# A change to a kernel

A Trainium2 kernel in raw Bass. Each change is traced through the code before it is run; then its result is given, and at the end why.

## The inputs

From the reference program:

~~~python
kernel_name = 'mk_seq_postln_d1_jaxref_r4_94e149'
~~~

The reference program's inputs, by name, type and shape:

~~~text
L0_attn_x: float32 [16, 1024, 256]
L0_attn_qW: float32 [4, 64, 64]
L0_attn_qb: float32 [4, 64]
L0_attn_kW: float32 [4, 64, 64]
L0_attn_kb: float32 [4, 64]
L0_attn_vW: float32 [4, 64, 64]
L0_attn_vb: float32 [4, 64]
L0_attn_oW: float32 [4, 64, 64]
L0_attn_ob: float32 [4, 64]
L0_attn_J: float32 [256]
L0_ffn_router_w: float32 [16, 256]
L0_ffn_correction_bias: float32 [16]
L0_ffn_gate_w: float32 [16, 256, 64]
L0_ffn_up_w: float32 [16, 256, 64]
L0_ffn_down_w: float32 [16, 64, 256]
L0_ffn_shared_gate_w: float32 [512, 256]
L0_ffn_shared_up_w: float32 [512, 256]
L0_ffn_shared_down_w: float32 [256, 512]
~~~

## The kernel

This version passes the check below. Parts that the changes do not touch are left out, as marked.

~~~python
from contextlib import ExitStack
import concourse.bass as bass
import numpy as np
from concourse import mybir
ALU = mybir.AluOpType
ACT = mybir.ActivationFunctionType
F32 = mybir.dt.float32
F16 = mybir.dt.float16
BF16 = mybir.dt.bfloat16
AX = mybir.AxisListType.X
P = 128
B, T, D = 16, 1024, 256
HEADS, DH, COMP = 16, 16, 64
NHG = 4
ST = T // P
QS = 256.0
SIGN = {(1, 0): -1.0, (2, 0): -1.0, (3, 0): -1.0, (2, 1): -1.0, (3, 2): -1.0, (1, 3): -1.0}
NTOK = B * T
TB = 512
NTB = NTOK // TB
SUB = TB // P
E, EH, HS = 16, 64, 512
# ... lines 23 to 25 left out
XS = 256.0
RSQRT = ("x", "half", "y0", "u1", "v1", "y1", "u2", "v2", "y2", "u3", "v3", "y3")
def rsqrt(dve, V, S, rnd, last, y, x, u, eps, scale):
    def step(ins):
        ins.then_inc(S.sem, 1)
    I32 = mybir.dt.int32
    S.wait(dve, rnd, last)
    step(V.tensor_scalar(u, x, eps, scale, ALU.add, ALU.mult))
    S.wait(dve, rnd, "x")
    step(V.tensor_scalar(y.bitcast(I32), u.bitcast(I32), 1, None, ALU.logical_shift_right))
    S.wait(dve, rnd, "half")
    step(V.tensor_scalar(y.bitcast(I32), y.bitcast(I32), -1.0, float(0x5f3759df), ALU.mult, ALU.add))
    for n in (1, 2, 3):
        S.wait(dve, rnd, f"y{n - 1}")
        step(V.tensor_tensor(x, y, y, ALU.mult))
        S.wait(dve, rnd, f"u{n}")
        step(V.scalar_tensor_tensor(out=x, in0=x, scalar=-0.5, in1=u, op0=ALU.mult, op1=ALU.mult))
        S.wait(dve, rnd, f"v{n}")
        step(V.scalar_tensor_tensor(out=y, in0=x, scalar=1.5, in1=y, op0=ALU.add, op1=ALU.mult))
class Steps:
    def __init__(self, sem, names):
        self.sem, self.at, self.n = sem, {s: i + 1 for i, s in enumerate(names)}, len(names)
    def wait(self, eng, rnd, step):
        eng.wait_ge(self.sem, rnd * self.n + self.at[step])
# ... lines 50 to 56 left out
def attention(nc, x, qW, qb, kW, kb, vW, vb, oW, ob, J, x1):
    xrows = x.rearrange("b t d -> (b t) d")
    with ExitStack() as ctx:
        def sb(name, shape, dt=F32):
            return ctx.enter_context(nc.sbuf_tensor(name, shape, dt))
        def sem(name):
            return ctx.enter_context(nc.semaphore(name))
        qk = sb("qk", [P, 2, 2, HEADS // 2, T], F16)
        vall = sb("v_all", [P, 2, ST, D])
        vstat = sb("v_stat", [P, ST, 4, 2, DH])
        prob = sb("prob", [P, 8, T])
        osb = sb("osb", [P, T])
        onorm = sb("o_norm", [P, T])
        rden = sb("rden", [P, 2, 16])
# ... lines 71 to 78 stand in the diff
        qkn = sb("qkn", [P, 2, 4, COMP])
        n2 = sb("n2", [P, 2, COMP])
# ... lines 81 to 87 stand in the diff
        bqkv = sb("bqkv", [P, 3, D])
        bo = sb("bo", [P, D])
        id32 = sb("id32", [P, P])
        jt = sb("jt", [P, 4])
        st6 = sb("st6", [P, ST, 6])
        mv = sb("mv", [P, ST, 2])
        rstd = sb("rstd", [P, ST])
        ru = sb("ru", [P, ST])
        spare = sb("spare", [P, 1])
        pspare = sb("pspare", [P, ST])
        base = prob[:, 0:3, :].rearrange("p a b -> p (a b)")
        wbase = base[:, 0:768].rearrange("p (m w o) -> p m w o", m=3, w=4)
        wobase = base[:, 768:1024].rearrange("p (w o) -> p w o", w=4)
        bbase = base[:, 1024:2048].rearrange("p (m w o) -> p m w o", m=4, w=4)
# ... lines 102 to 112 stand in the diff
        pool_setup = sem("pool_setup")
        dve_setup = sem("dve_setup")
        act_setup = sem("act_setup")
        w_max = sem("w_max")
        x_loaded = sem("x_loaded")
        y_loaded = sem("y_loaded")
        y_biased = sem("y_biased")
        x1_stored = sem("x1_stored")
        scores_done = sem("scores_done")
        exp_done = sem("exp_done")
        pv_done = sem("pv_done")
        v_staged = sem("v_staged")
# ... lines 125 to 141 stand in the diff
        def each_iteration(eng, prologue, body, tail, batch_end=lambda b, par: None):
            def batch(b, par, edge):
                for hg in range(NHG):
                    body(b * 4 + hg, hg, b, par, edge)
                batch_end(b, par)
            prologue()
            batch(0, 0, "first")
# ... lines 149 to 151 left out
            batch(B - 3, 1, "")
            batch(B - 2, 0, "last but one")
            batch(B - 1, 1, "last")
            tail()
        def products(hg, b, edge):
            if edge == "first" and hg < 2:
                return None, None
# ... lines 159 to 167 stand in the diff
            def load_x(w):
                if not (isinstance(w, int) and w == 0):
                    PL_X.wait(sp, w - 1, "lo")
                sp.dma_start(xt[:], xrows[bass.ds(w * 2 * P, 2 * P), :].rearrange("(k p) d -> p k d", p=P)).then_inc(x_loaded, 16)
            def turn_x(w, k):
# ... lines 173 to 182 stand in the diff
                sp.dma_start_transpose(qk[:, par, :, :, s * P:s * P + P].rearrange("p m a t -> p (m a) t"),
                                       parts[:, k].rearrange("p m h s d -> p (m h s d)")).then_inc(turned[k], 16)
            def prologue():
                load_x(0)
                for m, v in enumerate((qb, kb, vb, ob)):
                    sp.dma_start(bbase[:, m], v.partition_broadcast(P)).then_inc(w_loaded, 16)
                for j in range(4):
                    for second in range(2):
                        r = 32 * j + DH * second
                        sp.dma_start(wobase[r:r + DH], oW[:, DH * j:DH * j + DH].rearrange("w d o -> d w o")).then_inc(wo_loaded, 16)
# ... lines 193 to 198 left out
            def body(g, hg, b, par, edge):
# ... lines 200 to 203 left out
                if hg == 0:
                    if edge != "first":
                        sp.wait_ge(x1_stored, b * 16)
                    sp.dma_start(ysb[:, par], token_tiles(xrows, b)).then_inc(y_loaded, 16)
# ... lines 208 to 212 left out
            def store(b, par):
                DV_LN.wait(sp, b, f"out{ST - 1}")
                sp.dma_start(token_tiles(x1, b), ysb[:, par]).then_inc(x1_stored, 16)
            def batch_end(b, par):
                if isinstance(b, int) and b == 0:
                    sp.sem_inc(x1_stored, 16)
                else:
                    store(b - 1, 1 - par)
            def tail():
                store(B - 1, 1)
                sp.wait_ge(x1_stored, 16 * (B + 1))
            each_iteration(sp, prologue, body, tail, batch_end)
        @block.gpsimd
        def _(pool):
            link, count = small_math(pool, nc, pool_setup)
            link(nc.gpsimd.memset(id32[:], 0.0))
            link(nc.gpsimd.affine_select(out=id32[:], in_=id32[:], compare_op=ALU.not_equal, fill=1.0, base=0,
# ... lines 230 to 243 stand in the diff
            split_x(1, 1)
            link(nc.gpsimd.memset(rows4[:], 1.0))
            link(nc.gpsimd.affine_select(out=rows4[:], in_=rows4[:], compare_op=ALU.is_ge, fill=0.0, base=0,
                                         pattern=[[-32, 4]], channel_multiplier=1))
            link(nc.gpsimd.affine_select(out=rows4[:], in_=rows4[:], compare_op=ALU.is_ge, fill=0.0, base=DH - 1,
                                         pattern=[[32, 4]], channel_multiplier=-1))
            link(nc.gpsimd.tensor_tensor(rows4[:, 0:2], rows4[:, 0:2], rows4[:, 2:4], ALU.add))
# ... lines 251 to 254 left out
            pool.wait_ge(w_loaded, 16 * NW)
            pool.wait_ge(wo_loaded, 16 * 8)
            for i in range(4):
                for o in range(4):
                    minus = (i, o) in SIGN
                    cols = slice(o * COMP, o * COMP + COMP)
# ... lines 261 to 264 left out
                    if i == 0:
                        nc.gpsimd.tensor_copy(bo[:, cols], src).then_inc(pool_setup, 1)
                    else:
                        nc.gpsimd.tensor_tensor(bo[:, cols], bo[:, cols], src, ALU.subtract if minus else ALU.add).then_inc(pool_setup, 1)
# ... lines 269 to 275 left out
            pool.wait_ge(dve_setup, DVE_SETUP)
            def stage_v(g, hg, par, s, first):
                if not first:
                    pool.wait_ge(pv_done, (g - 1) * 2 * ST + 2 * s + 2)
# ... lines 280 to 282 left out
            def body(g, hg, b, par, edge):
                if hg == 0:
                    DV_V.wait(pool, b * ST + ST - 1, "v")
# ... lines 286 to 289 left out
                if hg == 0:
                    pool.wait_ge(y_loaded, b * 16 + 16)
                    for s in range(ST):
                        nc.gpsimd.tensor_tensor(ysb[:, par, s], ysb[:, par, s], bo[:], ALU.add).then_inc(y_biased, 1)
            each_iteration(pool, lambda: None, body, lambda: None)
        @block.scalar
        def _(act):
            for m, w in enumerate((qW, kW, vW)):
                for half in range(2):
                    act.dma_start(wbase[64 * half:64 * half + 64, m], w.rearrange("w d o -> d w o")).then_inc(w_loaded, 16)
            act.wait_ge(dve_setup, J_REDUCED)
# ... lines 301 to 306 stand in the diff
                    if n % 2 == 0 and not (hg == 0 and edge == "first" and n < 8):
                        act.wait_ge(pv_done, g * 2 * ST + n // 2 - 3)
                    if hg == 0 and edge == "first" and n == 0:
                        act.wait_ge(pool_setup, POOL_SETUP)
                    nc.scalar.activation(prob[:, n % 8, :], psS[:, n % 2, :], ACT.Exp,
                                         scale=DH ** -0.5 / (QS * QS)).then_inc(exp_done, 1)
            each_iteration(act, lambda: None, body, lambda: None)
        @block.vector
        def _(dve):
# ... lines 316 to 325 left out
            def step(S, ins):
                ins.then_inc(S.sem, 1)
# ... lines 328 to 337 left out
            def unscale_of_x(w, k):
                DV_S.wait(dve, w, "pow")
                step(DV_S, V.tensor_scalar(xun[:, k], xpow[:, k], wun[:, 0:1], None, ALU.mult))
                step(DV_S, V.tensor_scalar(xunv[:, k], xpow[:, k], wunv[:, 0:1], None, ALU.mult))
            scale_of_x(0, 0)
            V.memset(vstat[:], 1.0).then_inc(dve_setup, 1)
            c[0] += 1
            dve.wait_ge(act_setup, 1)
            link(V.tensor_reduce(jt[:, 0:1], jk, AX, ALU.add))
# ... lines 347 to 357 stand in the diff
                    else:
# ... lines 359 to 368 stand in the diff
            link(V.tensor_scalar(ones, ones, ec, None, ALU.mult))
            dve.wait_ge(w_max, 2)
            link(V.tensor_scalar(wun[:], wall[:], 1e-15, 2.0 ** -10, ALU.max, ALU.mult))
            link(V.tensor_scalar(wun[:].bitcast(mybir.dt.int32), wun[:].bitcast(mybir.dt.int32), 0x7f800000, None, ALU.bitwise_and))
            link(V.reciprocal(wpow[:], wun[:]))
            link(V.tensor_scalar(hi, flat, wpow[:, 0:1], None, ALU.mult))
            link(V.scalar_tensor_tensor(out=lo, in0=flat, scalar=wpow[:, 0:1], in1=hi, op0=ALU.mult, op1=ALU.subtract))
            link(V.tensor_tensor(wunv[:], wun[:], ec, ALU.mult))
            assert c[0] == DVE_SETUP, c[0]
            dve.sem_inc(proj_added, 1)
            unscale_of_x(0, 0)
# ... lines 380 to 395 stand in the diff
                step(S, V.tensor_tensor(qkn[:], qkb[:], qkb[:], ALU.mult))
                S.wait(dve, u, "sq")
                step(S, V.tensor_tensor(qkn[:, :, 0:2], qkn[:, :, 0:2], qkn[:, :, 2:4], ALU.add))
                S.wait(dve, u, "n2a")
                step(S, V.tensor_tensor(n2[:], qkn[:, :, 0], qkn[:, :, 1], ALU.add))
            def inverse_norms(u):
                rsqrt(dve, V, S, u, "n2", rn[:], n2[:], nu[:], 1e-6, 1.0 / (QS * QS))
            def normalise(u, buf, free):
                S.wait(dve, u, RSQRT[-1])
                for_m = rn[:].unsqueeze(2).to_broadcast([P, 2, 4, COMP])
                step(S, V.tensor_tensor(qkn[:], qkb[:], for_m, ALU.mult))
                S.wait(dve, u, "norm")
                q, k = by_head(qkn, 0), by_head(qkn, 1)
                if free is not None:
                    dve.wait_ge(turned[buf], free)
                step(S, V.tensor_copy(parts[:, buf, 0, :, 0, :], q))
                step(S, V.tensor_copy(parts[:, buf, 1, :, 0, :], k))
            def low_parts(u, buf):
                q, k = by_head(qkn, 0), by_head(qkn, 1)
                S.wait(dve, u, "qhi")
                step(S, V.tensor_tensor(parts[:, buf, 0, :, 2, :], q, parts[:, buf, 0, :, 0, :], ALU.subtract))
                S.wait(dve, u, "khi")
                step(S, V.tensor_tensor(parts[:, buf, 1, :, 1, :], k, parts[:, buf, 1, :, 0, :], ALU.subtract))
                S.wait(dve, u, "qlo")
                step(S, V.tensor_copy(parts[:, buf, 0, :, 1:4:2, :], parts[:, buf, 0, :, 0:4:2, :]))
                S.wait(dve, u, "klo")
                step(S, V.tensor_copy(parts[:, buf, 1, :, 2:4, :], parts[:, buf, 1, :, 0:2, :]))
            def norm(g, second):
                N = DV_NORM
                def turn(h):
                    dve.wait_ge(pv_done, g * 2 * ST + 2 * ST - 1 + h)
# ... lines 427 to 429 left out
                def divide(h):
                    cols = slice(512 * h, 512 * h + 512)
                    turned = osb[:, cols].rearrange("p (b r) -> p b r", r=32)
                    mine = onorm[:, cols].rearrange("p (b r) -> p b r", r=32)[:, :, DH * second:DH * second + DH]
                    N.wait(dve, g, f"o{h}")
                    step(N, V.reciprocal(rden[:, h], turned[:, :, DH]))
                    N.wait(dve, g, f"r{h}")
                    step(N, V.tensor_tensor(mine, turned[:, :, 0:DH], rden[:, h].unsqueeze(2).to_broadcast([P, 16, DH]), ALU.mult))
                    if second:
# ... lines 439 to 449 stand in the diff
                    step(DV_LN, V.bn_stats(st6[:, s, :], ysb[:, par, s, :]))
            def ln_mean(n):
                DV_LN.wait(dve, n, f"stats{ST - 1}")
                V.memset(spare[:], 0.0)
                for s in range(ST):
# ... lines 455 to 457 left out
            def ln_out(n, par, tiles=range(ST)):
                DV_LN.wait(dve, n, RSQRT[-1])
                for s in tiles:
                    step(DV_LN, V.tensor_scalar(ysb[:, par, s, :], ysb[:, par, s, :], mv[:, s, 0:1], rstd[:, s:s + 1],
                                                ALU.subtract, ALU.mult))
            def prologue():
                for u in range(ST):
                    k, w = u % 2, u // 2
# ... lines 466 to 482 stand in the diff
                def scale_next():
                    if pairs_ahead(hg, edge):
                        scale_of_x(g + 5, 1 - hg % 2)
                        unscale_of_x(g + 5, 1 - hg % 2)
# ... lines 487 to 526 stand in the diff
                ln_stats(B - 1, 1)
                ln_mean(B - 1)
                ln_rstd(B - 1)
                ln_out(B - 1, 1)
# ... lines 531 to 557 stand in the diff
            def scores(g, hg, par, s, j, first):
                n = 4 * s + j
                if not (first and n < 2):
                    pe.wait_ge(exp_done, g * 32 + n - 1)
                pair, h = hg * 2 + j % 2, j // 2
                for e in range(2):
                    r = slice(64 * e, 64 * e + 64)
                    mm = pe.matmul(psS[:, n % 2, 512 * e:512 * e + 512], qk[r, par, 1, pair, P * s:P * s + P],
                                   qk[r, par, 0, pair, 512 * h:512 * h + 512], start=True, stop=True, tile_position=(64 * e, 0))
                mm.then_inc(scores_done, 1)
            def pv(g, s, h):
# ... lines 569 to 571 left out
                if s == 0 and not (isinstance(g, int) and g == 0):
                    DV_NORM.wait(pe, g - 1, f"o{h}")
                for j in range(4):
                    mm = pe.matmul(psO[32 * j:32 * j + 32, h, :], vstat[:, s, j].rearrange("p a d -> p (a d)"),
                                   prob[:, (4 * s + 2 * h + j // 2) % 8, 512 * (j % 2):512 * (j % 2) + 512], start=(s == 0), stop=(s == ST - 1),
                                   tile_position=(0, 32 * j))
# ... lines 578 to 645 stand in the diff
                    for k in range(2):
                        pe.wait_ge(turned[k], 16 * (b * 4 + 4))
                for s in range(ST):
                    for j in range(4):
                        scores(g, hg, par, s, j, first)
                        if j == 1 and not (first and s == 0):
# ... lines 652 to 657 left out
                        if j in (0, 2):
                            filler(g, hg, b, edge, 2 * s + j // 2)
            def tail():
# ... lines 661 to 668 stand in the diff
POOL_IDS = 2
POOL_SETUP = POOL_IDS + 8 + 4 * 8 + 1
def feed_forward(nc, x1, rw, cb, gw, uw, dw, sgw, suw, sdw, out):
    with ExitStack() as ctx:
        def sb(name, shape, dt=F32):
            return ctx.enter_context(nc.sbuf_tensor(name, shape, dt))
        def ps(name, shape):
            return ctx.enter_context(nc.psum_tensor(name, shape, F32))
        def sem(name):
            return ctx.enter_context(nc.semaphore(name))
# ... lines 679 to 699 left out
        xT = sb("xTb", [P, 2, 2, TB])
# ... lines 701 to 732 left out
        pool_setup, pe_setup, dve_setup = sem("fpool_setup"), sem("fpe_setup"), sem("fdve_setup")
# ... lines 734 to 736 left out
        PE_F = Steps(sem("pe_front"), ["x0", "x1", "logits", "comb"])
        AC_F = Steps(sem("act_front"), ["x0", "h0", "x1", "h1", "sigmoid"])
        DV_X = Steps(sem("fdve_x"), ["l0", "l1"])
# ... lines 740 to 743 left out
        DV_F = Steps(sem("dve_front"), RSTEPS)
        PE_C = Steps(sem("pe_chunk"), [f"{n}{c}" for c in range(CH) for n in ("gate", "up", "comb")[:3 if c < CR else 2]])
# ... lines 746 to 748 left out
        DV_C = Steps(sem("dve_chunk"), [f"{n}{c}" for c in range(CH) for n in ("g", "u", "h")[:3 if c < CR else 2]])
        DV_L = Steps(sem("dve_lnb"), ["y"] + [f"s{i}" for i in range(SUB)] + [f"a{i}" for i in range(SUB)] + [*RSQRT]
# ... lines 751 to 754 left out
        def tiles(eng, prologue, main, tail):
# ... lines 756 to 762 left out
        def rows(a, i):
            return a[bass.ds(i * TB, TB), :].rearrange("(s p) d -> p s d", p=P)
        def step(S, ins):
            ins.then_inc(S.sem, 1)
# ... lines 767 to 769 left out
        def _(sp):
            def load(i, k):
                sp.dma_start(xb[:, k], rows(x1, i)).then_inc(x_loaded[k], 16)
            def prologue():
                load(0, 0)
                sp.dma_start(rl[0:E], rw).then_inc(shared_loaded, 16)
                sp.dma_start(cbias[:], cb.partition_broadcast(P)).then_inc(shared_loaded, 16)
                for half in range(2):
                    sp.dma_start(wg[:, half, 0:CR, :].rearrange("p c (e h) -> p (c e) h", e=2),
                                 gw[:, P * half:P * half + P, :].rearrange("e c h -> c e h")).then_inc(loads[0], 16)
                sp.dma_start(wd[:, 0:CR, :], dw.rearrange("(c e) h o -> (e h) c o", e=2)).then_inc(loads[2], 16)
                sp.sem_inc(stored, 16)
            def store(i):
                DV_L.wait(sp, i, f"n{SUB - 1}")
                sp.dma_start(rows(out, i), y[:]).then_inc(stored, 16)
            def main(i, k, edge):
                if edge != "last":
                    if edge != "first":
                        DV_L.wait(sp, i - 1, "y")
# ... lines 789 to 791 left out
            def tail():
                store(NTB - 1)
                sp.wait_ge(stored, 16 * (NTB + 1))
            tiles(sp, prologue, main, tail)
        @block.gpsimd
        def _(pool):
# ... lines 798 to 812 left out
            pool.wait_ge(dve_setup, MAXIMA)
            nc.gpsimd.partition_all_reduce(wall[:], wmax[:], P, bass.bass_isa.ReduceOp.max).then_inc(wmax_all, 1)
        @block.scalar
        def _(act):
            def front(i, k, what):
# ... lines 818 to 821 left out
                else:
                    PE_F.wait(act, i, "logits")
                    step(AC_F, nc.scalar.activation(sc[:].rearrange("p s e -> p (s e)"), psF[:, 0:SUB * E], ACT.Sigmoid,
                                                    scale=1.0 / XS))
# ... lines 826 to 830 left out
            def prologue():
                for src, dst in ((sgw, sgl), (suw, sul), (sdw, sdl)):
                    act.dma_start(dst[:], src.rearrange("(s p) d -> p s d", p=P)).then_inc(shared_loaded, 16)
                for half in range(2):
                    act.dma_start(wu[:, half, 0:CR, :].rearrange("p c (e h) -> p (c e) h", e=2),
                                  uw[:, P * half:P * half + P, :].rearrange("e c h -> c e h")).then_inc(loads[1], 16)
                for what in range(3):
                    front(0, 0, what)
                act.wait_ge(dve_setup, SCALES)
                for m in range(3):
                    nc.scalar.activation(wh[:, m, 0], wf[:, m], ACT.Identity, scale=wscale[:, m:m + 1]).then_inc(high_setup, 1)
            def main(i, k, edge):
                for c in range(CH):
# ... lines 844 to 848 left out
                    nc.scalar.activation(sig[:, c % 2, :], psG[:, c % 2, :], ACT.Sigmoid,
                                         scale=unscale[:, 0:1]).then_inc(sig_done, 1)
# ... lines 851 to 858 left out
        def _(dve):
            V = nc.vector
            banks = [psG[:, 0], psG[:, 1], psU[:, 0], psU[:, 1], psD[:, 0], psD[:, 1]]
            dsts = [wg[:, 0, CR:], wg[:, 1, CR:], wu[:, 0, CR:], wu[:, 1, CR:], wd[:, CR:, 0:P], wd[:, CR:, P:2 * P]]
            for n, (bank, dst) in enumerate(zip(banks, dsts)):
                dve.wait_ge(pe_setup, n + 2)
                V.tensor_copy(dst, bank.rearrange("p (s t) -> p s t", t=P)).then_inc(dve_setup, 1)
                if n == 0:
                    V.tensor_copy(wr[:], psC[:, 0:2 * E].rearrange("p (a e) -> p a e", a=2)).then_inc(dve_setup, 1)
            def find_maxima(*matrices):
                dve.wait_ge(dve_setup, NS)
                for m in matrices:
                    dve.wait_ge(loads[m], 16 * NLOADS[m])
                    V.tensor_reduce(wmax[:, m:m + 1], wf[:, m], AX, ALU.max, apply_absolute_value=True).then_inc(dve_setup, 1)
            def scale_weights():
                done = MAXIMA
                def link(ins):
                    nonlocal done
                    ins.then_inc(dve_setup, 1)
                    done += 1
                    dve.wait_ge(dve_setup, done)
# ... lines 880 to 890 left out
                for m in range(3):
                    dve.wait_ge(high_setup, m + 1)
                    V.scalar_tensor_tensor(out=wh[:, m, 1], in0=wf[:, m], scalar=wscale[:, m:m + 1], in1=wh[:, m, 0],
                                           op0=ALU.mult, op1=ALU.subtract).then_inc(dve_setup, 1)
# ... lines 895 to 898 left out
            def low(i, c):
                dve.wait_ge(high_done, i * CH + c + 1)
                V.tensor_tensor(hid16[:, c % 4, 1, :], hid[:, c % 2, :], hid16[:, c % 4, 0, :], ALU.subtract).then_inc(low_done, 1)
# ... lines 902 to 960 left out
            def combine(i, k):
# ... lines 962 to 966 left out
                DV_F.wait(dve, i, "r1")
# ... lines 968 to 1055 left out
        def _(pe):
            pe.wait_ge(pool_setup, FPOOL_SETUP)
            pe.wait_ge(shared_loaded, 16 * 5)
            for a in range(2):
                mm = pe.transpose(psC[:, E * a:E * a + E], rl[0:E, P * a:P * a + P], id32[0:E, 0:E])
            mm.then_inc(pe_setup, 1)
            for src, dst in ((sgl, psG), (sul, psU)):
                for a in range(2):
                    for s in range(CS):
                        mm = pe.transpose(dst[:, a, P * s:P * s + P], src[:, s, P * a:P * a + P], id32[:])
                    mm.then_inc(pe_setup, 1)
            for r in range(2):
                for s in range(CS):
                    mm = pe.transpose(psD[:, r, P * s:P * s + P], sdl[:, r, P * s:P * s + P], id32[:])
                mm.then_inc(pe_setup, 1)
            def front_x(i, k, a, load):
# ... lines 1072 to 1075 left out
                for s in range(SUB):
                    mm = pe.transpose(psF[:, P * s:P * s + P], xb[:, k, s, P * a:P * a + P], id32[:])
                step(PE_F, mm)
            def front_logits(i, k):
                AC_F.wait(pe, i, "h1")
                for s in range(SUB):
                    for a in range(2):
                        mm = pe.matmul(psF[:, E * s:E * s + E], xT[:, k, a, P * s:P * s + P], wr[:, a, :], start=(a == 0), stop=(a == 1))
                step(PE_F, mm)
            def front_comb(i, k):
                DV_F.wait(pe, i, "c3")
                for s in range(SUB):
                    mm = pe.transpose(psFh[:, P * s:P * s + P], comb[:, s, :], idb[:])
                step(PE_F, mm)
            def gate_up(i, k, c, edge):
                for w_, ps_, name in ((wg16, psG, "gate"), (wu16, psU, "up")):
# ... lines 1092 to 1096 left out
                    for a in range(2):
                        for wp, xp in ((0, 0), (0, 1), (1, 0)):
                            mm = pe.matmul(ps_[:, c % 2, :], w_[:, wp, a, c, :], xT16[:, k, xp, a, :],
# ... lines 1100 to 1109 left out
            def down(i, c, first_tile):
                pe.wait_ge(low_done, i * CH + c + 1)
                if c == 0 and first_tile:
                    pe.wait_ge(dve_setup, SCALES + 3)
                elif c == 0:
                    DV_L.wait(pe, i - 1, "y")
                for s in range(SUB):
                    for hp, wp in ((0, 0), (0, 1), (1, 0)):
                        mm = pe.matmul(psD[:, s // 2, D * (s % 2):D * (s % 2) + D], hid16[:, c % 4, hp, P * s:P * s + P],
# ... lines 1119 to 1153 left out
MAXIMA = 7 + 3
# ... lines 1155 to 1175 left out
~~~

## The check

Each version is built for the chip and then run in the instruction-level simulator with its race detector on. The run must end, and the outputs must be finite and agree with the reference within bounds. A version can fail by a data race, a semaphore race, a deadlock, NaN or inf, wrong values, a read of memory that it has not written, or a refusal by the build. The simulator fills memory that was never written with NaN and refuses most reads of bytes that still belong to an earlier tile. The race detector takes semaphore waits and drains, with what follows from them, as order. Queue order serves between TensorE's matmuls and transposes, except in the row-tile case below; on another engine it does not order a compute instruction's write after an earlier compute instruction's read, whatever the distance. It also counts as data races, when nothing orders them, two engines on one PSUM bank and 32-partition quadrant, reads included; two matmuls from different row tiles of one tiling mode into one bank and quadrant; and two Pool instructions in which different Q7 cores both read or both write the same 16 partitions, the cores being counted from each operand's start partition. A wait on an engine's compute instruction covers its earlier compute instructions. Most reads of SBUF or PSUM bytes last written under another tensor's name are refused, padding included.

## Change 1, to the kernel above

~~~diff
--- before.py
+++ after.py
@@ -71,8 +71,8 @@
         ot = sb("ot", [P, T])
         ysb = sb("y", [P, 2, ST, D])
         xt = sb("x_tile", [P, 2, D])
-        x16 = sb("x_parts", [P, 2, 2, D], F16)
-        xT = sb("xT", [P, 2, 2, 2, 2, P], F16)
+        x16 = sb("x_parts", [P, 2, 2, 4, 2, COMP], F16)
+        xT = sb("xT", [P, 2, 2, 2, 4, P], F16)
         xpow, xinv, xun, xunv = (sb(n, [P, 2, 2]) for n in ("x_pow", "x_inv", "x_un", "x_unv"))
         wpow, wall, wun, wunv = (sb(n, [P, 1]) for n in ("wq_pow", "wq_all", "wq_un", "wq_unv"))
         qkb = sb("qkb", [P, 2, 4, COMP])
@@ -81,7 +81,7 @@
         rn = sb("rn", [P, 2, COMP])
         nu = sb("nu", [P, 2, COMP])
         parts = sb("parts", [P, 2, 2, HEADS, 4, DH], F16)
-        wqkv = sb("wqkv", [P, 2, 2, 3, D], F16)
+        wqkv = sb("wqkv", [P, 2, 4, 2, D], F16)
         wo = sb("wo", [P, 2, D])
         half = sb("half", [P, 2, 2])
         rows4 = sb("rows4", [P, 4])
@@ -102,11 +102,10 @@
         jrow = base[:, 2048:2304]
         jk = base[:, 2304:2560]
         wtmp = base[:, 2560:3072].rearrange("p (m o) -> p m o", m=2)
-        wfull = prob[:, 3:5, :].rearrange("p a b -> p (a b)")[:, 0:1536].rearrange("p (a m o) -> p a m o", a=2, m=3)
+        wfull = prob[:, 3:5, :].rearrange("p a b -> p (a b)").rearrange("p (c m o) -> p c m o", c=4, m=2)
         psS = ctx.enter_context(nc.psum_tensor("psS", [P, 2, T], F32))
         psO = ctx.enter_context(nc.psum_tensor("psO", [P, 2, 512], F32))
-        pr0 = ctx.enter_context(nc.psum_tensor("pr0", [P, 512], F32))
-        pr1 = ctx.enter_context(nc.psum_tensor("pr1", [P, 512], F32))
+        pr = ctx.enter_context(nc.psum_tensor("pr", [P, 2, 512], F32))
         j_loaded = sem("j_loaded")
         w_loaded = sem("w_loaded")
         wo_loaded = sem("wo_loaded")
@@ -125,17 +124,17 @@
         proj_done = sem("proj_done")
         proj_added = sem("proj_added")
         DV_S = Steps(sem("dve_scale"), ["max", "clamp", "pow", "inv", "un", "unv"])
-        PL_X = Steps(sem("pool_x"), ["hi", "xs", "lo"])
+        PL_X = Steps(sem("pool_x"), ["hi0", "hi1", "xs", "lo"])
         x_turned = sem("x_turned")
         turned = [sem(f"qk_turned{k}") for k in range(2)]
         sp_passed = sem("sp_passed")
-        PE_QK = Steps(sem("pe_qk"), ["q", "k"])
+        PE_QK = Steps(sem("pe_qk"), ["qk"])
         PE_V = Steps(sem("pe_v"), ["v"])
         DV_QKV = Steps(sem("dve_qkv"), ["qk", "sq", "n2a", "n2", *RSQRT, "norm", "qhi", "khi", "qlo", "klo", "qdup", "kdup"])
         DV_V = Steps(sem("dve_v"), ["v"])
         DV_LN = Steps(sem("dve_ln"), [f"stats{s}" for s in range(ST)] + [f"mean{s}" for s in range(ST)] + [*RSQRT]
                       + [f"out{s}" for s in range(ST)])
-        DV_NORM = Steps(sem("dve_norm"), ["o0", "o1", "r0", "m0", "r1", "m1"])
+        DV_NORM = Steps(sem("dve_norm"), ["o0", "r0", "m0", "o1", "r1", "m1"])
         DV_OT = Steps(sem("dve_ot"), ["n0", "n1"])
         NW = 6 + 4
         block = ctx.enter_context(nc.Block())
@@ -159,9 +158,10 @@
             return b * 2 + hg // 2 - 1, (0, 1) if hg % 2 == 0 else (2, 3)
         def pairs_ahead(hg, edge):
             return {"last": 0, "last but one": min(NHG - 1 - hg, 2)}.get(edge, 2)
-        OGROUPS = [(0, 0), (1, 2), (0, 4), (1, 6)]
+        OGROUPS = [0, 2, 4, 6]
         NOG = len(OGROUPS)
-        PIECES = ("q a", "k a", "q b", "k b", "out 0", "out 1", "v a", "v b")
+        PIECES = {0: "qk a", 1: "qk a", 3: "out 0", 4: "out 0", 6: "qk b", 7: "qk b", 9: "out 1", 10: "out 1", 12: "v", 13: "v"}
+        PART = {0: 0, 1: 1, 3: 0, 4: 1, 6: 0, 7: 1, 9: 0, 10: 1, 12: 0, 13: 1}
         @block.sync
         def _(sp):
             sp.dma_start(jrow, J.partition_broadcast(P)).then_inc(j_loaded, 16)
@@ -173,10 +173,10 @@
                 PL_X.wait(sp, w, "lo")
                 sp.sem_inc(sp_passed, 1)
                 if not (isinstance(w, int) and w < 2):
-                    PE_V.wait(sp, 2 * (w - 2) + 1, "v")
+                    PE_V.wait(sp, w - 2, "v")
                     sp.sem_inc(sp_passed, 1)
-                sp.dma_start_transpose(xT[:, k].rearrange("p k t a b -> p (k t a) b"),
-                                       x16[:].rearrange("p k t d -> p (k t d)")).then_inc(x_turned, 16)
+                sp.dma_start_transpose(xT[:, k].rearrange("p t k c b -> p (t k c) b"),
+                                       x16[:].rearrange("p t k c e r -> p (t k c e r)")).then_inc(x_turned, 16)
             def turn_qk(u, k, par, s):
                 DV_QKV.wait(sp, u, "kdup")
                 sp.sem_inc(sp_passed, 1)
@@ -230,14 +230,19 @@
                                          pattern=[[-1, P]], channel_multiplier=1))
             def split_x(w, k):
                 G, by = nc.gpsimd, xinv[:, k].unsqueeze(2).to_broadcast([P, 2, D])
+                twice = xt[:].rearrange("p k (c r) -> p (k c) r", r=COMP).unsqueeze(2).to_broadcast([P, 8, 2, COMP])
+                hi, lo = (x16[:, t].rearrange("p k c e r -> p (k c) e r") for t in range(2))
                 DV_S.wait(pool, w, "inv")
                 if not (isinstance(w, int) and w == 0):
                     pool.wait_ge(x_turned, 16 * w)
-                G.tensor_tensor(x16[:, :, 0], xt[:], by, ALU.mult).then_inc(PL_X.sem, 1)
-                PL_X.wait(pool, w, "hi")
+                for tile in range(2):
+                    of_tile = xinv[:, k, tile:tile + 1].unsqueeze(2).unsqueeze(3).to_broadcast([P, 4, 2, COMP])
+                    G.tensor_tensor(x16[:, 0, tile], xt[:, tile].rearrange("p (c r) -> p c r", r=COMP).unsqueeze(2).to_broadcast([P, 4, 2, COMP]),
+                                    of_tile, ALU.mult).then_inc(PL_X.sem, 1)
+                PL_X.wait(pool, w, "hi1")
                 G.tensor_tensor(xt[:], xt[:], by, ALU.mult).then_inc(PL_X.sem, 1)
                 PL_X.wait(pool, w, "xs")
-                G.tensor_tensor(x16[:, :, 1], xt[:], x16[:, :, 0], ALU.subtract).then_inc(PL_X.sem, 1)
+                G.tensor_tensor(lo, twice, hi, ALU.subtract).then_inc(PL_X.sem, 1)
             split_x(0, 0)
             pool.wait_ge(w_max, 1)
             nc.gpsimd.partition_all_reduce(wall[:], wpow[:], P, bass.bass_isa.ReduceOp.max).then_inc(w_max, 1)
@@ -301,6 +306,11 @@
             nc.scalar.activation(jk, jrow, ACT.Sin).then_inc(act_setup, 1)
             act.wait_ge(dve_setup, J_SUMMED)
             nc.scalar.activation(jt[:, 1:2], jt[:, 0:1], ACT.Exp, scale=0.1 / D).then_inc(act_setup, 1)
+            act.wait_ge(w_loaded, 16 * NW)
+            for i in range(4):
+                for o in range(4):
+                    nc.scalar.activation(wfull[64:P, i, :, o * COMP:o * COMP + COMP], wbase[64:P, 1:3, o ^ i, :], ACT.Copy,
+                                         scale=SIGN.get((i, o), 1.0)).then_inc(act_setup, 1)
             def body(g, hg, b, par, edge):
                 for n in range(4 * ST):
                     act.wait_ge(scores_done, g * 32 + n + 1)
@@ -347,11 +357,10 @@
             assert c[0] == J_SUMMED
             dve.wait_ge(w_loaded, 16 * NW)
             for i in range(4):
-                rows = slice(64 * (i % 2), 64 * (i % 2) + 64)
                 for o in range(4):
                     sgn = SIGN.get((i, o), 1.0)
                     cols = slice(o * COMP, o * COMP + COMP)
-                    V.tensor_scalar(wfull[rows, i // 2, :, cols], wbase[rows, :, o ^ i, :], sgn, None, ALU.mult).then_inc(dve_setup, 1)
+                    V.tensor_scalar(wfull[0:64, i, :, cols], wbase[0:64, 0:3:2, o ^ i, :], sgn, None, ALU.mult).then_inc(dve_setup, 1)
                     src = bbase[:, 0:3, o ^ i, :]
                     if i == 0:
                         V.tensor_copy(bqkv[:, :, cols], src).then_inc(dve_setup, 1)
@@ -359,10 +368,10 @@
                         V.tensor_tensor(bqkv[:, :, cols], bqkv[:, :, cols], src, ALU.add if sgn > 0 else ALU.subtract).then_inc(dve_setup, 1)
                 c[0] += 8
                 dve.wait_ge(dve_setup, c[0])
-            dve.wait_ge(act_setup, 2)
+            dve.wait_ge(act_setup, 2 + 16)
             ec = jt[:, 1:2]
-            flat = wfull.rearrange("p a m o -> p (a m o)")
-            hi, lo = (wqkv[:, t].rearrange("p a m o -> p (a m o)") for t in range(2))
+            flat = wfull.rearrange("p c m o -> p (c m o)")
+            hi, lo = (wqkv[:, t].rearrange("p c m o -> p (c m o)") for t in range(2))
             V.tensor_reduce(wpow[:], flat, AX, ALU.max, apply_absolute_value=True).then_inc(w_max, 1)
             link(V.tensor_scalar(bqkv[:, 2], bqkv[:, 2], ec, None, ALU.mult))
             ones = vstat[:, :, :, 1, :].rearrange("p s j d -> p (s j) d")
@@ -380,16 +389,16 @@
             S = DV_QKV
             def by_head(a, m):
                 return a[:, m].rearrange("p c (j d) -> p (c j) d", j=4)
-            def take_qk(u, k, pair, qk=pr1):
-                PE_QK.wait(dve, u, "k")
-                step(S, V.scalar_tensor_tensor(out=qkb[:].rearrange("p m c o -> p (m c o)"), in0=qk[:, 0:512],
-                                               scalar=xun[:, pair, k:k + 1], in1=bqkv[:, 0:2].rearrange("p m o -> p (m o)"),
+            def take_qk(u, k, pair, banks=pr[:]):
+                PE_QK.wait(dve, u, "qk")
+                step(S, V.scalar_tensor_tensor(out=qkb[:].rearrange("p m c o -> p m (c o)"), in0=banks[:, :, 0:D],
+                                               scalar=xun[:, pair, k:k + 1], in1=bqkv[:, 0:2],
                                                op0=ALU.mult, op1=ALU.add))
-            def take_v(u, k, pair, par, s, staged, v=None):
-                PE_V.wait(dve, u + (v is None and k == 0), "v")
+            def take_v(w, k, pair, par, s, staged):
+                PE_V.wait(dve, w, "v")
                 if staged is not None:
                     dve.wait_ge(v_staged, staged)
-                step(DV_V, V.scalar_tensor_tensor(out=vall[:, par, s, :], in0=pr0[:, D * k:D * k + D] if v is None else v[:, 0:D], scalar=xunv[:, pair, k:k + 1],
+                step(DV_V, V.scalar_tensor_tensor(out=vall[:, par, s, :], in0=pr[:, k, 0:D], scalar=xunv[:, pair, k:k + 1],
                                                in1=bqkv[:, 2], op0=ALU.mult, op1=ALU.add))
             def squares(u):
                 S.wait(dve, u, "qk")
@@ -439,11 +448,11 @@
                         N.wait(dve, g, f"m{h}")
                         step(DV_OT, V.transpose(ot[:, cols], onorm[:, cols]))
                 return turn, divide
-            def add_proj(pr, par, i):
-                bank, t = OGROUPS[i]
-                dve.wait_ge(proj_done, pr * NOG + i + 1)
-                dst = ysb[:, par, t:t + 2].rearrange("p s d -> p (s d)")
-                V.tensor_tensor(dst, dst, (pr1 if bank else pr0)[:], ALU.add).then_inc(proj_added, 1)
+            def add_proj(n, par, i):
+                t = OGROUPS[i]
+                dve.wait_ge(proj_done, n * NOG + i + 1)
+                dst = ysb[:, par, t:t + 2]
+                V.tensor_tensor(dst, dst, pr[:, :, 0:D], ALU.add).then_inc(proj_added, 1)
             def ln_stats(n, par):
                 dve.wait_ge(proj_added, (n + 1) * 2 * NOG + 1)
                 for s in range(ST):
@@ -466,17 +475,19 @@
                     if k == 0:
                         scale_of_x(w + 1, (w + 1) % 2)
                         unscale_of_x(w + 1, (w + 1) % 2)
-                    take_qk(u, k, w % 2, psS[:, 0, 512 * k:])
+                    take_qk(u, k, w % 2, psS[:, k].rearrange("p (m c) -> p m c", m=2))
                     squares(u)
                     inverse_norms(u)
-                    take_v(u, k, w % 2, 0, u, None, psS[:, 1, 512 * k:])
+                    if k:
+                        for tile in range(2):
+                            take_v(w, tile, w % 2, 0, 2 * w + tile, None)
                     normalise(u, k, 16 * (u // 2) if u > 1 else None)
                     low_parts(u, k)
             def body(g, hg, b, par, edge):
                 nxt, prep = 1 - par, edge != "last"
                 ua, ub = (g + 4) * 2, (g + 4) * 2 + 1
                 norm_group = not (edge == "first" and hg == 0)
-                pr, two = products(hg, b, edge)
+                n, two = products(hg, b, edge)
                 po = 1 - par if hg < 2 else par
                 norm_1, norm_2 = (edge != "first" and hg == h for h in (2, 3))
                 staged = None if edge == "first" else b * NHG * ST
@@ -487,40 +498,39 @@
                 if norm_group:
                     turn, divide = norm(g - 1, hg % 2 == 0)
                     turn(0)
+                    divide(0)
                     turn(1)
-                    divide(0)
-                scale_next()
-                if norm_group:
-                    divide(1)
+                for k, u in enumerate((ua, ub)):
+                    if prep:
+                        take_qk(u, k, hg % 2)
+                        squares(u)
+                        inverse_norms(u)
+                        normalise(u, k, 16 * (g + 4))
+                    if two:
+                        if hg == 2 and k == 0:
+                            dve.wait_ge(y_biased, b * ST + ST)
+                        add_proj(n, po, two[k])
+                    if prep:
+                        low_parts(u, k)
+                    if k == 0:
+                        scale_next()
+                        if norm_group:
+                            divide(1)
                 if norm_1:
                     ln_stats(b - 1, 1 - par)
                 if norm_2:
                     ln_rstd(b - 1)
                 if prep:
-                    for k, u in enumerate((ua, ub)):
-                        take_qk(u, k, hg % 2)
-                        squares(u)
-                        inverse_norms(u)
-                        normalise(u, k, 16 * (g + 4))
-                        low_parts(u, k)
-                if two:
-                    if hg == 2:
-                        dve.wait_ge(y_biased, b * ST + ST)
-                    add_proj(pr, po, two[0])
-                    add_proj(pr, po, two[1])
+                    for k in range(2):
+                        take_v(g + 4, k, hg % 2, nxt, hg * 2 + k, staged)
                 if norm_1:
                     ln_mean(b - 1)
-                if prep:
-                    take_v(ua, 0, hg % 2, nxt, hg * 2, staged)
                 if norm_2:
                     ln_out(b - 1, 1 - par)
-                if prep:
-                    take_v(ub, 1, hg % 2, nxt, hg * 2 + 1, staged)
             def tail():
                 turn, divide = norm(4 * B - 1, True)
                 for h in range(2):
                     turn(h)
-                for h in range(2):
                     divide(h)
                 for i in range(NOG):
                     add_proj(2 * B - 1, 1, i)
@@ -531,27 +541,24 @@
             each_iteration(dve, prologue, body, tail)
         @block.tensor
         def _(pe):
-            def project(m, k, buf, out_, parts_of_c=range(2)):
-                for a in parts_of_c:
+            def project(slot, tiles, buf, banks, done, part=None):
+                for c in range(4) if part is None else (2 * part, 2 * part + 1):
                     for xp, wp in ((0, 0), (1, 0), (0, 1)):
-                        mm = pe.matmul(out_, xT[:, buf, k, xp, a, :], wqkv[:, wp, a, m, :], start=(a == 0 and xp == wp),
-                                       stop=(a == 1 and wp == 1), skip_group_check=True)
-                return mm
-            def project_qk(m, k, buf, half):
-                mm = project(m, k, buf, pr1[:, D * m:D * m + D], half)
-                if 1 in half:
-                    mm.then_inc(PE_QK.sem, 1)
-            def project_v(k, buf, half):
-                mm = project(2, k, buf, pr0[:, D * k:D * k + D], half)
-                if 1 in half:
-                    mm.then_inc(PE_V.sem, 1)
-            def out_proj(pr, hp, i, half=range(2)):
-                bank, t0 = OGROUPS[i]
-                DV_OT.wait(pe, pr, "n0" if t0 < 4 else "n1")
-                for t in half:
-                    mm = pe.matmul((pr1 if bank else pr0)[:, D * t:D * t + D], ot[:, P * (t0 + t):P * (t0 + t) + P],
-                                   wo[:, hp, :], start=True, stop=True, skip_group_check=True)
-                if 1 in half:
+                        for e in range(2):
+                            r = slice(64 * e, 64 * e + 64)
+                            mm = pe.matmul(banks[:, e, 0:D], xT[r, buf, xp, tiles[e], c, :], wqkv[r, wp, c, slot, :],
+                                           start=(c == 0 and xp == wp), stop=(c == 3 and wp == 1), tile_position=(64 * e, 0),
+                                           skip_group_check=True)
+                if part != 0:
+                    mm.then_inc(done, 1)
+            def out_proj(n, hp, i, part):
+                t0 = OGROUPS[i]
+                DV_OT.wait(pe, n, "n0" if t0 < 4 else "n1")
+                for e in range(2):
+                    t, r = e ^ part, slice(64 * e, 64 * e + 64)
+                    mm = pe.matmul(pr[:, t, 0:D], ot[r, P * (t0 + t):P * (t0 + t) + P], wo[r, hp, :], start=(part == 0),
+                                   stop=(part == 1), tile_position=(64 * e, 0), skip_group_check=True)
+                if part:
                     mm.then_inc(proj_done, 1)
             def added(pr, i):
                 pe.wait_ge(proj_added, pr * NOG + i + 2)
@@ -578,68 +585,53 @@
                 mm.then_inc(pv_done, 1)
             def prologue():
                 pe.wait_ge(dve_setup, DVE_SETUP)
-                for u in range(ST):
-                    w, k = u // 2, u % 2
-                    if k == 0:
-                        pe.wait_ge(x_turned, 16 * (w + 1))
-                    if u >= 2:
-                        DV_QKV.wait(pe, u - 2, "qk")
-                    for m in range(2):
-                        project(m, k, w % 2, psS[:, 0, 512 * k + D * m:512 * k + D * m + D]).then_inc(PE_QK.sem, 1)
-                    if u >= 2:
-                        DV_V.wait(pe, u - 2, "v")
-                    project(2, k, w % 2, psS[:, 1, 512 * k:512 * k + D]).then_inc(PE_V.sem, 1)
+                for w in range(ST // 2):
+                    pe.wait_ge(x_turned, 16 * (w + 1))
+                    for k in range(2):
+                        if w:
+                            DV_QKV.wait(pe, 2 * w - 2 + k, "qk")
+                        project(0, (k, k), w % 2, psS[:, k].rearrange("p (m c) -> p m c", m=2), PE_QK.sem)
+                    if w:
+                        DV_V.wait(pe, 2 * w - 1, "v")
+                    project(1, (0, 1), w % 2, pr[:], PE_V.sem)
                 for k in range(2):
-                    DV_V.wait(pe, ST - 2 + k, "v")
+                    DV_QKV.wait(pe, ST - 2 + k, "qk")
                 pe.wait_ge(pool_setup, POOL_SETUP)
             def filler(g, hg, b, edge, slot):
+                if slot not in PIECES:
+                    return
                 prep = edge != "last"
-                pr, two = products(hg, b, edge)
+                n, two = products(hg, b, edge)
                 hp = (hg // 2 - 1) % 2
                 ua, ub = (g + 4) * 2, (g + 4) * 2 + 1
-                buf = hg % 2
-                piece, half = PIECES[slot // 2], range(2) if slot % 2 else ()
-                if not half:
-                    return
-                opens = 0 in half
-                if prep and piece == "q a":
+                piece, part = PIECES[slot], PART.get(slot)
+                opens = part != 1
+                if prep and piece == "qk a":
                     if opens:
                         pe.wait_ge(x_turned, 16 * (g + 5))
-                        if hg == 0 and edge != "first":
-                            added(2 * b - 2, 3)
-                        elif hg == 3 or hg and edge != "first":
-                            added(b * 2 + (hg - 1) // 2 - 1, 1 if hg % 2 else 3)
-                        elif hg:
-                            DV_QKV.wait(pe, ua - 1, "qk")
-                    project_qk(0, 0, buf, half)
-                if prep and piece == "k a":
-                    project_qk(1, 0, buf, half)
-                if prep and piece == "q b":
-                    if opens:
+                        DV_V.wait(pe, ua - 1, "v")
+                    project(0, (0, 0), hg % 2, pr[:], PE_QK.sem, part)
+                if prep and piece == "qk b":
+                    if opens and two:
+                        added(n, two[0])
+                    elif opens:
                         DV_QKV.wait(pe, ua, "qk")
-                    project_qk(0, 1, buf, half)
-                if prep and piece == "k b":
-                    project_qk(1, 1, buf, half)
-                if two and piece == "out 0":
-                    if opens and (prep or hg == 0):
-                        DV_V.wait(pe, ua - 1, "v")
+                    project(0, (1, 1), hg % 2, pr[:], PE_QK.sem, part)
+                if prep and piece == "v":
+                    if opens and two:
+                        added(n, two[1])
                     elif opens:
-                        added(pr, two[0] - 2)
-                    out_proj(pr, hp, two[0], half)
-                if two and piece == "out 1":
-                    if opens and prep:
                         DV_QKV.wait(pe, ub, "qk")
-                    elif opens:
-                        added(pr, two[1] - 2)
-                    out_proj(pr, hp, two[1], half)
-                if prep and piece == "v a":
-                    if opens and two:
-                        added(pr, two[0])
-                    elif opens and hg:
-                        DV_V.wait(pe, ua - 1, "v")
-                    project_v(0, buf, half)
-                if prep and piece == "v b":
-                    project_v(1, buf, half)
+                    project(1, (0, 1), hg % 2, pr[:], PE_V.sem, part)
+                for k in range(2):
+                    if two and piece == f"out {k}":
+                        if opens and prep:
+                            DV_QKV.wait(pe, ub if k else ua, "qk")
+                        elif opens and hg == 0 and k == 0:
+                            DV_V.wait(pe, ua - 1, "v")
+                        elif opens:
+                            added(n, two[k] - 1)
+                        out_proj(n, hp, two[k], part)
             def body(g, hg, b, par, edge):
                 first = hg == 0 and edge == "first"
                 if hg == 0:
@@ -661,8 +653,9 @@
                 g = 4 * B - 1
                 pv(g, ST - 1, 1)
                 for i in range(NOG):
-                    added(2 * B - 1, i - 2)
-                    out_proj(2 * B - 1, 1, i)
+                    added(2 * B - 1, i - 1)
+                    for part in range(2):
+                        out_proj(2 * B - 1, 1, i, part)
             each_iteration(pe, prologue, body, tail)
 J_REDUCED, J_SUMMED = 5, 7
 DVE_SETUP = J_SUMMED + 4 * 8 + 8
~~~

### Trace

1. Diff in order.
   - Lines 71-87: `x16` becomes [P,2,2,4,2,64], `xT` [P,2,2,2,4,P], `wqkv` [P,2,4,2,D].
   - Lines 102-112: `wfull` covers 2048 floats of `prob` planes 3 and 4. `pr0` and `pr1` become `pr`, two banks.
   - Lines 125-141: step lists of PL_X, PE_QK and DV_NORM change.
   - Lines 159-167: OGROUPS, PIECES and PART.
   - Sync: PE_V wait and the transpose views.
   - Pool: `split_x` writes duplicated parts.
   - ACT: 16 added copies into `wfull[64:P]`.
   - DVE: setup writes rows 0:64; `take_qk`, `take_v`, `add_proj`, prologue, body and tail are reordered.
   - PE: `project` and `out_proj` use row tiles at 0 and 64. Prologue, filler and tail are rewritten.

2. Space. `x16` grows 2 to 4 KiB, `xT` 4 to 8, `wqkv` 6 to 8. The printed tensors come to about 186 KiB (qk 64, prob 32, v_all 16, y 16, the rest small), which lies well below about 208. PSUM is psS 4 banks, psO 2, pr 2: eight in all.

3. Layout of x. The source view is `(t k c e r)`, 2048 columns, so 16 blocks of 128. Block (t,k,c) holds (e r), so partition 64e+r of `xT[:, buf, t, k, c]` holds x[64c+r] in both halves. `project` reads `xT[r, buf, xp, tiles[e], c, :]`, [64,128], in the same index order.

4. Weights. DVE writes rows 0:64 from `wbase[0:64, 0:3:2, ...]`, that is q and v. ACT writes rows 64:128 from `wbase[64:P, 1:3, ...]`, k and v. Slot 0 is q above and k below; slot 1 is v in both. Block o^i with SIGN (i,o) matches between the two engines. Are all the bytes written before the max is taken? `dve.wait_ge(act_setup, 2 + 16)` and the DVE's own `c[0]` wait close it. The DVE count per i is still 8, so DVE_SETUP stands.

5. Do ACT's copies read loaded bytes? `act.wait_ge(w_loaded, 16 * NW)` covers all ten DMAs, none of which waits for ACT's later work. `prob` is overwritten by Exp only after scores, which follow `pe.wait_ge(dve_setup, DVE_SETUP)`.

6. Pool counts. `split_x` increments four times: hi0, hi1, xs, lo. Trip w=0 waits hi1 at 2, xs at 3; w=1 at 6 and 7. The in-place `xt` write follows the hi1 wait, and the last one follows xs. Both hi writes wait on x_turned. Shapes [P,4,2,64] and [P,8,2,64] agree.

7. PE prologue. For w=0, k=0, `psS[:, 0]` splits into two banks of 512: e=0 writes q in bank 0, e=1 writes k in bank 1. The two row tiles therefore stay in separate banks. For w=1 the rewrite waits `DV_QKV` for u=0 and u=1; the v banks wait `DV_V` for u=1. DVE takes v after k=1, both tiles, from PE_V w+1. Start is set at c=0 with xp==wp, once per bank; stop comes with the last product. In `project` row tile e always lands in bank e.

8. Could the new DVE order deadlock? At hg=0, a middle batch: turn(0), divide(0), turn(1) give o0, r0, m0, o1, which matches the new DV_NORM list. These need pv of g-1, the last of which PE issues early in g. PE's qk a (slots 0 and 1) needs only earlier v results. take_qk(ua) then frees out 0 (slots 3, 4), which needs n0 from divide(0). add_proj then frees qk b at slots 6, 7; take_qk(ub) frees out 1; its add frees v at 12, 13. For hg=1 the groups t0=4 and 6 need n1, given by divide(1) of the preceding body. No cycle appears. In the first batch, hg<2, the else arms wait for qk of ua and ub instead.

9. Sharing of `pr` with readers. take_qk reads both banks after PE_QK; the next writer waits either its `qk` step or `added`, which comes later on the DVE. take_v is followed by `DV_V.wait(pe, ua - 1, "v")`. In batch B-1, hg=0 out 0 waits DV_V and out 1 waits added(n, two[1]-1). These orders close by semaphores, DVE against PE.

10. PE against PE inside `out_proj`. The line is `t, r = e ^ part, slice(64 * e, 64 * e + 64)` with `tile_position=(64 * e, 0)` and output `pr[:, t, 0:D]`. Part 0: row tile 0 to bank 0, row tile 64 to bank 1. Part 1: row tile 0 to bank 1, row tile 64 to bank 0. Each bank thus receives from both row tiles. The Trainium skill (PSUM) says two TensorE writes from different row tiles of one tiling mode into one bank and quadrant collide, and software must synchronise them. The outputs span all 128 partitions, so every quadrant is shared.

11. Is there a wait that separates them? In the main loop slot 3 runs after scores n=6 and slot 4 after scores n=8. Before n=8 stands `pe.wait_ge(exp_done, g * 32 + 7)`, which means exp index 6, which waited for scores index 6. That was issued before slot 3, so it does not cover the part 0 matmuls. The pv calls and the lines at 652-657 are left out in part, so the loop alone leaves a small doubt.

12. The tail leaves none. For i=0: `added(2 * B - 1, i - 1)`, then `for part in range(2): out_proj(...)`. The issued matmuls are (row 0, bank 0), (row 64, bank 1), then the DV_OT wait, then (row 0, bank 1), (row 64, bank 0). The DV_OT wait in part 1 is the same value as in part 0, already met, and DVE's n0/n1 depends on no part 0 matmul; part 0 increments nothing. So (row 64, bank 1) is directly followed by (row 0, bank 1), accumulating into the same addresses. Queue order does not serve across row tiles of one tiling mode in one bank and quadrant, hence nothing orders the pair.

13. Could the arithmetic be right all the same? Summing rows 0:64 and 64:128 gives the full product, and start sits on part 0. In issue order the values are correct, so the fault is the missing order rather than the values.

14. Weighing: layouts, counts and cross-engine waits close. The row-tile writes of `out_proj` into one bank have no wait between them, on every schedule in the tail and apparently in the loop from the out pieces on. The forecast is a data race, a PSUM conflict between two TensorE row tiles.

Verdict before the run: it fails with a data race (chance of passing: 10 in 100).

### Result

The version failed with a data race.

~~~text
PsumBankConflict: PSUM bank conflict (core 0): PE WRITE(pr) and the earlier PE WRITE(pr) both use PSUM bank 7, partitions 0-31, and nothing orders them: the earlier instruction is PE instruction #736 and engine PE is only synchronized with PE instructions through #734. PSUM collision: two Tensor Engine matmuls from different row tiles (stationary operands at SBUF partitions 64 and 0, tiling mode 64x128) write the same PSUM bank quadrant (partitions 0-127 and 0-127) without ordering. The PE array runs different row tiles of one tiling mode concurrently; on trn2 this is NRT error 1004 (PSUM_COLLISION) at 4 or more fp32 columns per matmul and silently wrong sums at 1-2 columns.
Prior Instruction I-10187 :  PE Matmult out=[dt.float32@pr_set+512:[[1024, 128], [1, 256]]] in=[dt.float32@wo_set+32768:[[512, 64], [1, 256]], dt.float32@ot_set+65664:[[1024, 64], [1, 128]]] start_tensor_calc=True stop_tensor_calc=False tile_size=(64, 128) tile_position=(64, 0) 
Current Instruction I-10201 :  PE Matmult wait:S[dve_ot]>=1 out=[dt.float32@pr_set+512:[[1024, 128], [1, 256]]] in=[dt.float32@wo_set:[[512, 64], [1, 256]], dt.float32@ot_set+128:[[1024, 64], [1, 128]]] start_tensor_calc=False stop_tensor_calc=True tile_size=(64, 128) tile_position=(0, 0) 
~~~

## Trying a fix

Step 10 found this fault. Prior I-10187 is part 0, e=1: row tile 64, t=1, `pr_set+512`. Current I-10201 is part 1, e=0: row tile 0, same bank; its `dve_ot` wait covers neither. Part 1 needs a wait on part 0's completion, supplied inside `out_proj` for loop and tail.

~~~diff
--- before.py
+++ after.py
@@ -124,4 +124,5 @@
         proj_done = sem("proj_done")
         proj_added = sem("proj_added")
+        proj_half = sem("proj_half")
         DV_S = Steps(sem("dve_scale"), ["max", "clamp", "pow", "inv", "un", "unv"])
         PL_X = Steps(sem("pool_x"), ["hi0", "hi1", "xs", "lo"])
@@ -555,10 +556,11 @@
                 t0 = OGROUPS[i]
                 DV_OT.wait(pe, n, "n0" if t0 < 4 else "n1")
+                if part:
+                    pe.wait_ge(proj_half, n * NOG + i + 1)
                 for e in range(2):
                     t, r = e ^ part, slice(64 * e, 64 * e + 64)
                     mm = pe.matmul(pr[:, t, 0:D], ot[r, P * (t0 + t):P * (t0 + t) + P], wo[r, hp, :], start=(part == 0),
                                    stop=(part == 1), tile_position=(64 * e, 0), skip_group_check=True)
-                if part:
-                    mm.then_inc(proj_done, 1)
+                mm.then_inc(proj_done if part else proj_half, 1)
             def added(pr, i):
                 pe.wait_ge(proj_added, pr * NOG + i + 2)
~~~

Part 0's last matmul raises `proj_half`, and a wait on it covers the earlier one, so both bank crossings are ordered. Groups run in order of `n * NOG + i`, so the count is exact, and the increment is always issued before its wait, so no deadlock arises. `project` keeps row tile e in bank e. The added semaphore is the only new resource. The remaining risk is a second fault hidden behind this early stop, perhaps at left-out lines or in the last batches. Chance of passing: 77 in 100.

The patched version passed the check.

The run confirms the repair under the simulator's check, though the patched version was not run on a chip. It cures the fault: part 1 starts only after both part 0 matmuls complete, in the loop and the tail alike. The row tiles and the bank swap stay; the overlap of the two parts within one group is given up. `project` keeps row tile e in bank e, and the printed code shows no other place to mend.

## Why change 1 failed

Queue order between TensorE instructions does not serve across row tiles: where two of them, from different row tiles of one tiling mode, write one bank and quadrant, the earlier must be known complete before the later starts, by a semaphore wait, a chain of waits or a drain. The rule comes from the check, the message and the Trainium skill's PSUM page. Before the change, `out_proj` used all 128 rows of `ot` and `wo`, so no two row tiles met. A chip can be harmed where the two matmuls overlap in time: for 4 or more fp32 columns, and these write 256, that page reports PSUM_COLLISION, error 1004.

The trace in hindsight. The forecast was right, and steps 10 to 12 decided it.

Step 8 is false where it says qk a "needs only earlier v results": the code also has `pe.wait_ge(x_turned, 16 * (g + 5))`. The slip does not touch the fault.

Step 11 rested partly on left-out lines and kept "a small doubt" about the main loop. The message settles it: the wait `S[dve_ot]>=1` is n=0, "n0", so the first report comes in the loop, before the tail of step 12 is reached. The count in step 11 holds: the wait for 7 exps covers scores through n=6, ahead of slot 3. The patched version places its wait inside `out_proj`, so it does not depend on which of the two places is reached first.

To carry over. When matmuls from different row tiles of one tiling mode write one PSUM bank and quadrant, whether or not they accumulate, look for a semaphore wait, a chain of waits or a drain that orders the later after the completion of the earlier; TensorE queue order does not supply it.
